# A change to a kernel

A Trainium2 kernel in raw Bass. Each change is traced through the code before it is run; then its result is given, and at the end why.

## The inputs

The reference program's inputs, by name, type and shape:

~~~text
x: float32 [32, 128, 128]
cond_512: float32 [32, 64]
L0_cond_k_aff_w: float32 [128, 64]
L0_cond_k_aff_b: float32 [128]
L0_cond_k_w: float32 [128, 128]
L0_cond_k_b: float32 [128]
L0_cond_o_aff_w: float32 [128, 64]
L0_cond_o_aff_b: float32 [128]
L0_cond_o_w: float32 [128, 128]
L0_cond_o_b: float32 [128]
L0_ffn_Wr: float32 [8, 128]
L0_ffn_br: float32 [8]
L0_ffn_W1: float32 [8, 512, 128]
L0_ffn_b1: float32 [8, 512]
L0_ffn_W2: float32 [8, 128, 512]
L0_ffn_b2: float32 [8, 128]
L0_ffn_ln_w: float32 [128]
L0_ffn_ln_b: float32 [128]
~~~

## The kernel

This version passes the check below. Parts that the changes do not touch are left out, as marked.

~~~python
import math
from contextlib import ExitStack
import concourse.bass as bass
from concourse import mybir
class Chain:
    def __init__(self, engine, sem):
        self.engine, self.sem, self.n = engine, sem, 0
    def __call__(self, ins):
        self.n += 1
        ins.then_inc(self.sem, 1)
        self.engine.wait_ge(self.sem, self.n)
def adaln_ffn(nc, x, xt, heads, small, w1s, w2t, norm, b2, out):
    f32, i32, u32, bf16 = mybir.dt.float32, mybir.dt.int32, mybir.dt.uint32, mybir.dt.bfloat16
    ALU, ACT, AX = mybir.AluOpType, mybir.ActivationFunctionType, mybir.AxisListType
    N, B, F = x.shape
    S = heads.shape[0]
    E, Q = w2t.shape[1], w2t.shape[2]
    FF = 128 * Q
    H = 16
    D = F // H
    J = 4
    C = B // J
    R = H // 2 + 1
    TOP = 2
    K = TOP * J * C + E - 1
    LISTS = C + 1
    CAP = C * J
    OFFSET = E * (E - 1) // 2
    W = F + 2
    NX, NB, NY = 24, 7, 8
    LEAD, AHEAD = 11, 67
    PLACES, START = 8, 2
    P = 3
    FILL = 12
    DEMOD_EPS, LN_EPS = 1e-8, 1e-12
    SCALE = 1.0 / math.sqrt(D)
    NOWHERE = 1.0
    FAR = 65536.0
    def known(r):
        return K if r == LISTS - 1 else TOP * J * (r + 1) - E + 1
    release = [min(r for r in range(LISTS) if n < known(r)) for n in range(K)]
    def home(n):
        r = release[n]
        return n - TOP * J * r + E - 1, r
    def chunk_of(r):
        return min(r, C - 1)
# ... lines 47 to 51 left out
    LAST = q
    TILES = E * CAP + E - 1
    xs = nc.dram_tensor("xs", (TILES * 128, W), f32, kind="Internal").ap()
    yd = nc.dram_tensor("yd", (C * 128 * J * TOP, F), f32, kind="Internal").ap()
    b2d = nc.dram_tensor("b2d", (E, P, F), bf16, kind="Internal").ap()
    with ExitStack() as ctx:
        def sb(name, shape, dt=f32):
            return ctx.enter_context(nc.sbuf_tensor(name, shape, dt))
        def pb(name):
            return ctx.enter_context(nc.psum_tensor(name, [128, 512], f32))
        def sem(name):
            return ctx.enter_context(nc.semaphore(name))
# ... lines 64 to 71 left out
        before = sb("before", [128, 128], bf16)
        ones_b = sb("ones_b", [128, 128], bf16)
# ... lines 74 to 84 left out
        pair = sb("pair", [128, 4 * J * H * H])
        kk = pair[:, 0:4 * J * F].rearrange("p (u j a f) -> p u j a f", u=2, j=J, a=2)
        prob = pair[:, 4 * J * F:8 * J * F].rearrange("p (u j h s) -> p u j h s", u=2, j=J, h=H)
        prod = sb("prod", [128, J, R, F])
        SF = sb("SF", [128, J, 2, H, H])
        mx, rs, rinv = sb("mx", [128, J, H]), sb("rs", [128, J, H]), sb("rinv", [128, J, H])
        av = sb("av", [128, J, H, F])
        lg, top = sb("lg", [128, J, E]), sb("top", [128, J, 8])
        topi = sb("topi", [128, J, 8], u32)
        gap, th = sb("gap", [128, 2, J, TOP]), sb("th", [128, 2, J, TOP])
        pick = sb("pick", [128, 2, TOP, J, E])
        picked = sb("picked", [128, 2, J, E], bf16)
        at2, at3 = sb("at2", [128, J, E]), sb("at3", [128, TOP, J, E])
        row_x = sb("row_x", [128, C, TOP, J], i32)
        region = sb("region", [128, E])
        base = sb("base", [128, C, E])
        ended = sb("ended", [128, E], i32)
        tiled = sb("tiled", [128, E], i32)
        full = sb("full", [128, LISTS + 1, E], i32)
        first = sb("first", [128, LISTS + 1, E])
        earlier = sb("earlier", [128, E, 2, E])
        counted = sb("counted", [128, E, 2 * E])
        tile_gap = sb("tile_gap", [128, 2, 1 + 2 * E])
        change = sb("change", [128, 2, 2 * E])
        chosen = sb("chosen", [128, 2, 2 * E])
        found = sb("found", [128, 2])
        slotno = sb("slotno", [128, LISTS, 2])
        slot_tab = sb("slot_tab", [128, LISTS, 2], i32)
        last_row = sb("last_row", [128, C, E], i32)
        last_tile = sb("last_tile", [128, C, E], i32)
        needed = sb("needed", [128, C])
        through = sb("through", [128, C], i32)
        W1B = FF + Q
        xg = sb("xg", [128, NX, W])
        yb = fill[:, :, :].rearrange("p r f -> p (r f)")[:, 0:NY * F].rearrange("p (n f) -> p n f", n=NY)
        b2_sb = sb("b2_sb", [E, F])
        b2s = sb("b2s", [E, P, F], bf16)
        b2r = [sb(f"b2r{n}", [E, F]) for n in range(2)]
        xgT = sb("xgT", [F, 2, 128])
        w1b = sb("w1b", [F, NB, W1B])
        h = sb("h", [128, 2, Q, 128])
        late = [pair[:, n:n + W1B] for n in range(0, 4 * J * H * H - W1B + 1, W1B)]
        flat = prod[:, :, :, :].rearrange("p j r f -> p (j r f)")
        late += [flat[:, n:n + W1B] for n in range(0, J * R * F - W1B + 1, W1B)]
        LATE = next(n for n in range(K) if chunk_of(release[n]) == C - 1)
        assert K - LATE <= NB + len(late)
        assert TOP * J * (C - 1) + E - 1 <= AHEAD < K - 1
        def up_weights(n):
            if LATE <= n < LATE + len(late):
                return late[n - LATE], None
            m = n if n < LATE else n - len(late)
            return w1b[:, m % NB], m - NB
        left = SF[:, :, :, :, :].rearrange("p j a h s -> p (j a h s)")
        holds = left[:, 0:C * LISTS * E].rearrange("p (c r e) -> p c r e", c=C, r=LISTS)
        shift = left[:, 1024:1024 + LISTS * E].rearrange("p (r e) -> p r e", e=E)
        slot_of = left[:, 1280:1280 + C * E].rearrange("p (c e) -> p c e", e=E)
        spare = kT[:, :, :].rearrange("p j n -> p (j n)")
        stats = spare[:, 0:6 * B].rearrange("p (b k) -> p b k", k=6)
        twice, var, y0, y1, nb = (spare[:, n * B:(n + 1) * B].unsqueeze(2) for n in range(7, 12))
        yg = av[:, :, :, :].rearrange("p j h f -> p (j h f)").rearrange("p (c j t f) -> p c j t f", c=C, j=J, t=TOP)
        res = yg[:, :, :, 1]
        pX, pO, pZ, pR, pG, pY = (pb(n) for n in ("pX", "pO", "pZ", "pR", "pG", "pY"))
        pH = [pb("pH0"), pb("pH1")]
        pOZ = [pO, pZ]
        pxg, py = pG[:, 0:128], pY[:, 0:F]
        plg = pR[:, 0:J * E].rearrange("p (j e) -> p j e", e=E)
        prank = pR[:, 32:32 + J * E].rearrange("p (j e) -> p j e", e=E)
        pcount = pR[:, 64:64 + E]
        def tiles(p):
            return p[:, :].rearrange("p (j n) -> p j n", j=J)
        summed = {C - 1: pX}
        def whole(c):
            return tiles(summed[c]) if c in summed else yg[:, c, :, 0]
        names = ["heads_in", "small_in", "norm_in", "b2_in", "b2_kept", "b2_placed", "w2_in", "filled", "fill_set", "one_set",
                 "const0", "const1", "squared", "b2_split", "style_ps", "style_ready", "dsum_ps", "std_ready",
                 "demod_ready", "xT_ready", "kT_ps", "kT_ready", "k_ps", "kk_ready", "s_ready", "dup_ready", "sf_ready",
                 "dif_ready", "prob_ready", "av_ready", "o_ps", "oT_ready", "z_ps", "zT_ready", "zt_ps", "z_ready",
                 "lg_ps", "gap_ready", "th_ready", "picked_ready", "rank_ps", "placed", "aimed", "weighed",
                 "slots_ready", "xg_ps", "xgT_ready", "h_ps", "h_ready", "y_ps", "y_ready",
                 "res_in", "x_shifted", "y_landed", "needs_ready", "dev_ready", "scaled", "sum_ps", "fin_ready", "out_done", "dve_chain"]
        s = {n: sem(n) for n in names}
        xT_in = [sem(f"xT_in{n}") for n in range(2)]
        scattered = [sem(f"scattered{c}") for c in range(C)]
        xg_in = [sem(f"xg_in{n}") for n in range(NX)]
        w1_in = [sem(f"w1_in{n}") for n in range(NX)]
        y_out = [sem(f"y_out{n}") for n in range(NY)]
        y_in = [sem(f"y_in{c}") for c in range(C)]
        FILLS = -(-TILES // FILL)
        with nc.Block() as block:
            @block.sync
            def _(sp):
                def load(dst, src, done):
                    sp.dma_start(dst, src).then_inc(done, 16)
# ... lines 178 to 194 left out
                def load_tokens(n):
                    p, r = home(n)
                    sp.wait_ge(s["slots_ready"], r + 1)
                    sp.wait_ge(scattered[chunk_of(r)], 16 * TOP * J)
                    if n >= NX:
                        sp.wait_ge(y_out[(n - NX) % NY], 16 * ((n - NX) // NY + 1))
                    tile = sp.value_load(slot_tab[p:p + 1, r, 1:2])
                    load(xg[:, n % NX], xs[bass.ds(tile * 128, 128), :], xg_in[n % NX])
                def load_weights(n):
                    p, r = home(n)
                    sp.wait_ge(s["slots_ready"], r + 1)
                    expert = sp.value_load(slot_tab[p:p + 1, r, 0:1])
                    weights, used = up_weights(n)
                    if used is None:
                        sp.wait_ge(s["s_ready"], C)
                        sp.wait_ge(s["av_ready"], C * J)
                    elif used >= 0:
                        sp.wait_ge(s["h_ready"], used + 1)
                    load(weights, w1s[bass.ds(expert * F, F), :], w1_in[n % NX])
                def results_in(c):
                    if c in until:
                        sp.wait_ge(s["y_landed"], until[c])
                    rows = yd[c * 128 * J * TOP:(c + 1) * 128 * J * TOP, :]
                    load(yg[:, c], rows.rearrange("(p j t) f -> p j t f", j=J, t=TOP), y_in[c])
                def store(c):
                    sp.wait_ge(s["fin_ready"], c + 1)
                    load(out[:, c * J:c * J + J], res[:, c], s["out_done"])
                until = {}
                def slots_needed():
                    sp.wait_ge(s["o_ps"], J * (C + 1))
                    sp.wait_ge(s["needs_ready"], 1)
                    for c0, c in ((0, C // 2 - 1), (C // 2, C - 2), (C - 1, C - 1)):
                        until[c0] = sp.value_load(through[0:1, c:c + 1], min_val=1, max_val=K)
# ... lines 228 to 247 left out
                for u in range(NY):
                    sp.wait_ge(y_out[u], 16 * len(range(u, K, NY)))
                sp.wait_ge(s["out_done"], 16 * C)
            @block.gpsimd
            def _(pool):
                GP = nc.gpsimd
# ... lines 254 to 285 left out
                def scatter(c, t, j):
                    if (t, j) == (0, 0):
                        pool.wait_ge(s["z_ready"], c + 1)
                        pool.wait_ge(s["weighed"], c + 1)
                        pool.wait_ge(s["aimed"], c + 1)
                        if c == 0:
                            pool.wait_ge(s["filled"], 16 * FILLS)
                    index = bass.IndirectOffsetOnAxis(ap=row_x[:, c, t, j:j + 1], axis=0)
                    GP.indirect_dma_start(xs, index, zrow[:, c * J + j, t, :], None).then_inc(scattered[c], 16)
                def results_out(n):
                    pool.wait_ge(s["y_ready"], n + 1)
                    index = bass.IndirectOffsetOnAxis(ap=xg[:, n % NX, F:F + 1].bitcast(i32), axis=0)
                    GP.indirect_dma_start(yd, index, yb[:, n % NY, :], None, bounds_check=C * 128 * J * TOP - 1,
                                          oob_is_err=False).then_inc(y_out[n % NY], 16)
                    if n == LATE:
                        for m in range(LATE - NY, LATE):
                            pool.wait_ge(y_out[m % NY], 16 * (m // NY + 1))
                        pool.sem_inc(s["y_landed"], LATE)
                    elif n > LATE + 1:
                        confirm(n - 2)
                def confirm(n):
                    pool.wait_ge(y_out[n % NY], 16 * (n // NY + 1))
                    pool.sem_inc(s["y_landed"], 1)
                def places(c, a, b):
                    for q in range(c * PLACES + a, c * PLACES + b):
                        if q - 1 in slot_at:
                            results_out(slot_at[q - 1])
# ... lines 313 to 327 left out
            def _(act):
                A = nc.scalar
                act.dma_start(x_in[:, 0], xt[:, 0:J]).then_inc(xT_in[0], 16)
                act.wait_ge(s["one_set"], 1)
                A.activation(one[:, :], one[:, :], ACT.Sqrt)
                def per_batch(c, dst, src, scales, which, bias, done):
                    for j in range(J):
                        b = c * J + j
                        last = A.activation(dst[:, j], src[:, j], ACT.Identity, scale=scales[:, which, b:b + 1],
                                            bias=bias)
                    last.then_inc(done, 1)
                def style_tokens(c):
                    act.wait_ge(xT_in[c % 2], 16 * (c // 2 + 1))
                    if c:
                        act.wait_ge(s["kT_ps"], c)
                    per_batch(c, xT, x_in[:, c % 2], style, 0, 0.0, s["xT_ready"])
                def load_tokens(c):
                    act.wait_ge(s["xT_ready"], c - 1)
                    act.dma_start(x_in[:, c % 2], xt[:, c * J:c * J + J]).then_inc(xT_in[c % 2], 16)
                def demod_keys(c):
                    act.wait_ge(s["kT_ps"], c + 1)
                    per_batch(c, kT, tiles(pX), demod, 0, cols[:, 1:2], s["kT_ready"])
                def keys(c):
                    act.wait_ge(s["k_ps"], c + 1)
                    if c >= 2:
                        act.wait_ge(s["av_ready"], (c - 1) * J)
                    A.copy(kk[:, c % 2], tiles(pX).unsqueeze(2).broadcast_to([128, J, 2, F])
                           ).then_inc(s["kk_ready"], 1)
                def mirror(c):
                    act.wait_ge(s["s_ready"], c + 1)
                    A.copy(SF[:, :, 1, :, 1:H - R + 1], SF[:, :, 0, :, 1:H - R + 1]).then_inc(s["dup_ready"], 1)
                    act.wait_ge(s["dup_ready"], c + 1)
                    whole = SF[:, :, :, :, :]
                    turned = bass.AP(tensor=whole.tensor, offset=whole.offset + R * H + H - R,
                                     ap=[list(whole.ap[0]), [2 * H * H, J], [H, H], [H - 1, H - R]])
                    A.copy(SF[:, :, 0, :, R:H], turned).then_inc(s["sf_ready"], 1)
                def exponent(c):
                    act.wait_ge(s["dif_ready"], c + 1)
                    A.activation(prob[:, c % 2], SF[:, :, 0], ACT.Exp, scale=SCALE).then_inc(s["prob_ready"], 1)
                def style_output(c, j):
                    act.wait_ge(s["o_ps"], J * c + J + j + 1)
                    b = c * J + j
                    A.activation(oT[:, j], tiles(pOZ[j % 2])[:, j], ACT.Identity, scale=style[:, 1, b:b + 1]
                                 ).then_inc(s["oT_ready"], 1)
                def demod_output(c):
                    act.wait_ge(s["z_ps"], c + 1)
                    per_batch(c, zT, tiles(pZ), demod, 1, cols[:, 3:4], s["zT_ready"])
                def outputs(c):
                    act.wait_ge(s["zt_ps"], c + 1)
                    A.copy(zrow[:, c * J:c * J + J, :, 0:F], tiles(pZ).unsqueeze(2).broadcast_to([128, J, TOP, F])
                           ).then_inc(s["z_ready"], 1)
                def route(c):
                    act.wait_ge(s["gap_ready"], c + 1)
                    A.activation(th[:, c % 2], gap[:, c % 2], ACT.Tanh, scale=0.5).then_inc(s["th_ready"], 1)
                def tokens_in(n):
                    act.wait_ge(s["xg_ps"], n + 1)
                    if n >= 2:
                        act.wait_ge(s["h_ps"], n - 1)
                    A.copy(xgT[:, n % 2], pxg).then_inc(s["xgT_ready"], 1)
                def hidden(n):
                    act.wait_ge(s["h_ps"], n + 1)
                    if n >= 2:
                        act.wait_ge(s["y_ps"], n - 1)
                    weights, _ = up_weights(n)
                    for q in range(Q):
                        last = A.activation(h[:, n % 2, q], pH[n % 2][:, 128 * q:128 * q + 128], ACT.Gelu,
                                            bias=weights[:, FF + q:FF + q + 1])
                    last.then_inc(s["h_ready"], 1)
                def results(n):
                    act.wait_ge(s["y_ps"], n + 1)
                    if n >= NY:
                        act.wait_ge(y_out[n % NY], 16 * (n // NY))
                    A.activation(yb[:, n % NY], py, ACT.Copy, scale=xg[:, n % NX, F + 1:F + 2]
                                 ).then_inc(s["y_ready"], 1)
                def places(c, a, b):
                    for q in range(c * PLACES + a, c * PLACES + b):
                        if q + 1 in slot_at:
                            tokens_in(slot_at[q + 1])
                        if q in slot_at:
                            hidden(slot_at[q])
                        if q - 1 in slot_at:
                            results(slot_at[q - 1])
                act.wait_ge(s["style_ready"], 1)
                style_tokens(0)
                act.wait_ge(s["style_ready"], 2)
                A.activation(dtmp[:, :, :], dsum[:, :, :], ACT.Sqrt).then_inc(s["std_ready"], 1)
                act.wait_ge(s["demod_ready"], 1)
                demod_keys(0)
                style_tokens(1)
                keys(0)
                load_tokens(2)
                act.wait_ge(s["const1"], 1)
                for c in range(C + 1):
                    if c:
                        style_output(c - 1, J - 1)
                    places(c, 0, 1)
                    if c:
                        demod_output(c - 1)
                    if c + 3 < C:
                        load_tokens(c + 3)
                    places(c, 1, 2)
                    if c:
                        outputs(c - 1)
                    if c < C:
                        mirror(c)
                    places(c, 2, 3)
                    if c:
                        route(c - 1)
                    places(c, 3, 4)
                    if c < C:
                        exponent(c)
                    places(c, 4, 6)
                    if c + 1 < C:
                        demod_keys(c + 1)
                    places(c, 6, 7)
                    if c + 1 < C:
                        keys(c + 1)
# ... lines 445 to 453 left out
                def scale_results(c):
                    act.wait_ge(s["dev_ready"], 1 + c // (C // 2))
                    for j in range(J):
                        b = c * J + j
                        last = A.activation(res[:, c, j], whole(c)[:, j], ACT.Identity, scale=y1[:, b], bias=nb[:, b])
                    last.then_inc(s["scaled"], 1)
# ... lines 460 to 462 left out
            def _(dve):
                V = nc.vector
                link = Chain(dve, s["dve_chain"])
                V.memset(one[:, :], 1.0).then_inc(s["one_set"], 1)
                dve.wait_ge(s["small_in"], 16)
                V.tensor_tensor(out=sq[:, 0], in0=kwT, in1=kwT, op=ALU.mult)
                V.tensor_tensor(out=sq[:, 1], in0=owT, in1=owT, op=ALU.mult).then_inc(s["squared"], 1)
                dve.wait_ge(s["style_ps"], 1)
                V.tensor_tensor(out=style[:, 0], in0=pO[:, 0:B], in1=cols[:, 0:1].broadcast_to([F, B]), op=ALU.add)
                link(V.tensor_tensor(out=style[:, 1], in0=pO[:, B:2 * B], in1=cols[:, 2:3].broadcast_to([F, B]),
                                     op=ALU.add))
                V.tensor_tensor(out=style2[:, :, :], in0=style[:, :, :], in1=style[:, :, :], op=ALU.mult
                                ).then_inc(s["style_ready"], 1)
                dve.wait_ge(s["dsum_ps"], 1)
                V.tensor_scalar(out=dsum[:, :, :], in0=pZ[:, 0:2 * B].rearrange("p (a b) -> p a b", a=2),
                                scalar1=DEMOD_EPS, scalar2=None, op0=ALU.add).then_inc(s["style_ready"], 1)
                dve.wait_ge(s["std_ready"], 1)
                def rsqrt(out_, v, sd, t):
                    link(V.reciprocal(sd, sd))
                    link(V.tensor_tensor(out=t, in0=sd, in1=v, op=ALU.mult))
                    link(V.tensor_tensor(out=t, in0=t, in1=sd, op=ALU.mult))
                    link(V.tensor_scalar(out=t, in0=t, scalar1=-0.5, scalar2=1.5, op0=ALU.mult, op1=ALU.add))
                    return V.tensor_tensor(out=out_, in0=t, in1=sd, op=ALU.mult)
                rsqrt(demod[:, :, :], dsum[:, :, :], dtmp[:, :, :], style2[:, :, :]).then_inc(s["demod_ready"], 1)
                def window(half, j0, nj, dist):
                    whole = kk[:, :, :, :, :]
                    return bass.AP(tensor=whole.tensor, offset=kk[:, half, j0].offset,
                                   ap=[list(whole.ap[0]), [2 * F, nj], [D, dist], [1, F]])
                def scores(c):
                    dve.wait_ge(s["kk_ready"], c + 1)
                    link(V.tensor_tensor(out=prod[:, :, :, :], in0=tiles(pX).unsqueeze(2).broadcast_to([128, J, R, F]),
                                         in1=window(c % 2, 0, J, R), op=ALU.mult))
                    V.tensor_reduce(out=SF[:, :, 0, :, 0:R].rearrange("p j h s -> p j s h"),
                                    in_=prod[:, :, :, :].rearrange("p j r (h d) -> p j r h d", d=D), axis=AX.X,
                                    op=ALU.add).then_inc(s["s_ready"], 1)
                def split_biases():
                    dve.wait_ge(s["b2_in"], 16)
                    link(V.tensor_copy(b2s[:, 0], b2_sb[:, :]))
                    link(V.tensor_tensor(out=b2r[0][:, :], in0=b2_sb[:, :], in1=b2s[:, 0], op=ALU.subtract))
                    link(V.tensor_copy(b2s[:, 1], b2r[0][:, :]))
                    link(V.tensor_tensor(out=b2r[1][:, :], in0=b2r[0][:, :], in1=b2s[:, 1], op=ALU.subtract))
                    V.tensor_copy(b2s[:, 2], b2r[1][:, :]).then_inc(s["b2_split"], 1)
                def less_max(c):
                    dve.wait_ge(s["sf_ready"], c + 1)
                    link(V.tensor_reduce(out=mx[:, :, :], in_=SF[:, :, 0], axis=AX.X, op=ALU.max))
                    V.tensor_tensor(out=SF[:, :, 0], in0=SF[:, :, 0],
                                    in1=mx[:, :, :].unsqueeze(3).broadcast_to([128, J, H, H]), op=ALU.subtract
                                    ).then_inc(s["dif_ready"], 1)
                def normalise(c):
                    dve.wait_ge(s["prob_ready"], c + 1)
                    p = prob[:, c % 2]
                    link(V.tensor_reduce(out=rs[:, :, :], in_=p, axis=AX.X, op=ALU.add))
                    link(V.reciprocal(rinv[:, :, :], rs[:, :, :]))
                    link(V.tensor_tensor(out=p, in0=p, in1=rinv[:, :, :].unsqueeze(3).broadcast_to([128, J, H, H]),
                                         op=ALU.mult))
                def attend(c, j):
                    dve.wait_ge(s["o_ps"], J * c + j + 1)
                    p = prob[:, c % 2, j].rearrange("p h s -> p s h").unsqueeze(3).broadcast_to([128, H, H, D])
                    v = window(c % 2, j, 1, H)
                    v = bass.AP(tensor=v.tensor, offset=v.offset, ap=[list(v.ap[0]), [D, H], [D, H], [1, D]])
                    V.tensor_tensor(out=av[:, j].rearrange("p s (h d) -> p s h d", d=D), in0=p, in1=v, op=ALU.mult
                                    ).then_inc(s["av_ready"], 1)
                def choose(c):
                    u = c % 2
                    dve.wait_ge(s["lg_ps"], c + 1)
                    if c == 0:
                        dve.wait_ge(s["norm_in"], 16)
                        dve.wait_ge(s["const1"], 1)
                    link(V.tensor_tensor(out=lg[:, :, :], in0=plg, in1=br_row.unsqueeze(1).broadcast_to([128, J, E]),
                                         op=ALU.add))
# ... lines 533 to 542 left out
                    link(V.tensor_tensor(out=pick[:, u],
                                         in0=topi[:, :, 0:TOP].rearrange("p j t -> p t j").unsqueeze(3).broadcast_to(bc),
                                         in1=iota_e[:, :].unsqueeze(1).unsqueeze(1).broadcast_to(bc), op=ALU.is_equal))
                    V.tensor_tensor(out=picked[:, u], in0=pick[:, u, 0], in1=pick[:, u, 1], op=ALU.add
                                    ).then_inc(s["picked_ready"], 1)
                def weigh(c):
                    dve.wait_ge(s["th_ready"], c + 1)
                    V.tensor_scalar(out=zrow[:, c * J:c * J + J, :, F + 1], in0=th[:, c % 2], scalar1=0.5, scalar2=0.5,
                                    op0=ALU.mult, op1=ALU.add).then_inc(s["weighed"], 1)
                def place(c):
                    u = c % 2
                    taken = base[:, c - 1] if c else region[:, :]
                    dve.wait_ge(s["rank_ps"], c + 1)
                    V.tensor_tensor(out=base[:, c], in0=pcount, in1=taken, op=ALU.add)
                    V.tensor_tensor(out=at2[:, :, :], in0=prank, in1=taken.unsqueeze(1).broadcast_to([128, J, E]),
                                    op=ALU.add).then_inc(s["placed"], 1)
                    dve.wait_ge(s["placed"], c + 1)
                    link(V.tensor_tensor(out=at3[:, :, :, :],
                                         in0=at2[:, :, :].unsqueeze(1).broadcast_to([128, TOP, J, E]), in1=pick[:, u],
                                         op=ALU.mult))
                    with nc.allow_low_precision(reason="whole numbers"):
                        V.tensor_reduce(out=row_x[:, c], in_=at3[:, :, :, :], axis=AX.X, op=ALU.add
                                        ).then_inc(s["aimed"], 1)
                def complete(c):
                    link(V.tensor_scalar(out=ended[:, :], in0=base[:, c], scalar1=0.0, scalar2=None, op0=ALU.add))
                    link(V.tensor_scalar(out=full[:, c + 1], in0=ended[:, :], scalar1=7, scalar2=None,
                                         op0=ALU.logical_shift_right))
                def complete_last():
                    link(V.tensor_scalar(out=ended[:, :], in0=base[:, C - 1], scalar1=127.0, scalar2=None,
                                         op0=ALU.add))
                    link(V.tensor_scalar(out=full[:, LISTS], in0=ended[:, :], scalar1=7, scalar2=None,
                                         op0=ALU.logical_shift_right))
                    link(V.tensor_scalar(out=tiled[:, :], in0=full[:, C - 1], scalar1=1.0, scalar2=None, op0=ALU.add))
                    link(V.tensor_tensor(out=full[:, C], in0=tiled[:, :], in1=full[:, LISTS], op=ALU.min))
                def list_slots(n):
                    u = n % 2
                    both = full[:, n:n + 2].rearrange("p a e -> p (a e)")
                    link(V.tensor_tensor(out=counted[:, :, :],
                                         in0=both.unsqueeze(1).broadcast_to([128, E, 2 * E]),
                                         in1=earlier[:, :, :, :].rearrange("p k a e -> p k (a e)"), op=ALU.mult))
                    link(V.tensor_reduce(out=first[:, n + 1], in_=counted[:, :, :], axis=AX.X, op=ALU.add))
                    V.tensor_tensor(out=tile_gap[:, 1 - u, 1:1 + E], in0=full[:, n], in1=first[:, n + 1],
                                    op=ALU.subtract)
                    link(V.tensor_tensor(out=tile_gap[:, u, 1 + E:1 + 2 * E], in0=full[:, n], in1=first[:, n + 1],
                                         op=ALU.subtract))
                    link(V.tensor_tensor(out=change[:, 1], in0=tile_gap[:, u, 1:1 + 2 * E],
                                         in1=tile_gap[:, u, 0:2 * E], op=ALU.subtract))
                    since = first[:, n:n + 2].rearrange("p a e -> p (a e)").unsqueeze(1).broadcast_to([128, 2, 2 * E])
                    link(V.scalar_tensor_tensor(out=chosen[:, :, :], in0=since, scalar=slotno[:, n, 1:2],
                                                in1=change[:, :, :], op0=ALU.is_le, op1=ALU.mult))
# ... lines 593 to 616 left out
                def shift_residual(c):
                    if c == 0:
                        dve.wait_ge(s["res_in"], 16)
                    V.tensor_tensor(out=xall[:, c * J:c * J + J], in0=xall[:, c * J:c * J + J],
                                    in1=lnb.unsqueeze(1).broadcast_to([128, J, F]), op=ALU.add
                                    ).then_inc(s["x_shifted"], 1)
                def total(c):
                    b = c * J
                    if c in summed:
                        dve.wait_ge(s["sum_ps"], 1 + list(summed).index(c))
                    else:
                        dve.wait_ge(y_in[c], 16)
                        dve.wait_ge(s["z_ready"], c + 1)
                        link(V.tensor_tensor(out=yg[:, c, :, 0], in0=yg[:, c, :, 0], in1=yg[:, c, :, 1], op=ALU.add))
                        link(V.tensor_tensor(out=yg[:, c, :, 0], in0=yg[:, c, :, 0], in1=zrow[:, b:b + J, 0, 0:F],
# ... lines 632 to 651 left out
                def finish(c):
                    dve.wait_ge(s["scaled"], c + 1)
                    link(V.tensor_tensor(out=res[:, c], in0=res[:, c], in1=lnw.unsqueeze(1).broadcast_to([128, J, F]),
                                         op=ALU.mult))
                    dve.wait_ge(s["x_shifted"], c + 1)
                    V.tensor_tensor(out=res[:, c], in0=res[:, c], in1=xall[:, c * J:c * J + J], op=ALU.add
                                    ).then_inc(s["fin_ready"], 1)
                def combine():
                    for c0 in range(0, C, C // 2):
                        for c in range(c0, c0 + C // 2):
                            last = total(c)
                        link(last)
                        inverse_deviations(c0, c0 + C // 2)
                    for c in range(C):
                        finish(c)
# ... lines 667 to 692 left out
            def _(pe):
                PE = nc.tensor
                def transpose(dst, src, n=128):
                    return PE.transpose(dst, src, ident[0:n, 0:n])
                pe.wait_ge(s["heads_in"], 16)
                PE.matmul(pO[:, 0:B], affT[:, 0], condT, start=True, stop=True)
                PE.matmul(pO[:, B:2 * B], affT[:, 1], condT, start=True, stop=True).then_inc(s["style_ps"], 1)
                def project(c):
                    pe.wait_ge(s["xT_ready"], c + 1)
                    if c:
                        pe.wait_ge(s["s_ready"], c)
                    PE.matmul(pX[:, :], kwT, xT[:, :, :].rearrange("p j n -> p (j n)"), start=True, stop=True
                              ).then_inc(s["kT_ps"], 1)
                def keys(c):
                    pe.wait_ge(s["kT_ready"], c + 1)
                    for j in range(J):
                        last = transpose(tiles(pX)[:, j], kT[:, j])
                    last.then_inc(s["k_ps"], 1)
                def gather_heads(c, j):
                    if J * c + j >= 2:
                        pe.wait_ge(s["oT_ready"], J * c + j - 1)
                    if c and j == 1:
                        pe.wait_ge(s["z_ready"], c)
                    pe.wait_ge(s["av_ready"], J * c + j + 1)
                    for d in range(H):
                        last = PE.matmul(tiles(pOZ[j % 2])[:, j], av[:, j, d], ident[:, :], start=d == 0, stop=d == H - 1,
                                         is_transpose=True)
                    last.then_inc(s["o_ps"], 1)
                def project_out(c):
                    pe.wait_ge(s["oT_ready"], J * c + J)
                    if c:
                        pe.wait_ge(s["z_ready"], c)
                    PE.matmul(pZ[:, :], owT, oT[:, :, :].rearrange("p j n -> p (j n)"), start=True, stop=True
                              ).then_inc(s["z_ps"], 1)
                def outputs(c):
                    pe.wait_ge(s["zT_ready"], c + 1)
                    if c:
                        pe.wait_ge(s["placed"], c)
                    for j in range(J):
                        last = PE.matmul(plg[:, j], zT[:, j], wrT, start=True, stop=True)
                    last.then_inc(s["lg_ps"], 1)
                    for j in range(J):
                        last = transpose(tiles(pZ)[:, j], zT[:, j])
                    last.then_inc(s["zt_ps"], 1)
                def ranks(c):
                    u = c % 2
                    pe.wait_ge(s["picked_ready"], c + 1)
                    PE.matmul(prank, before[:, :], picked[:, u], start=True, stop=False)
                    for j in range(J - 1):
                        PE.matmul(prank[:, j + 1:J], ones_b[:, :],
                                  picked[:, u, j:j + 1].broadcast_to([128, J - 1 - j, E]), start=False,
                                  stop=j == J - 2)
                    for j in range(J):
                        last = PE.matmul(pcount, ones_b[:, :], picked[:, u, j], start=j == 0, stop=j == J - 1)
                    last.then_inc(s["rank_ps"], 1)
                expert_of = {}
                def tokens_in(n):
                    p, c = home(n)
                    pe.wait_ge(xg_in[n % NX], 16 * (n // NX + 1))
                    if n:
                        pe.wait_ge(s["xgT_ready"], n)
                    transpose(pxg, xg[:, n % NX, 0:F]).then_inc(s["xg_ps"], 1)
                    expert_of[n] = nc.values_load(slot_tab[p:p + 1, c, 0:1], (mybir.EngineType.PE,), min_val=0, max_val=E - 1,
                                              skip_runtime_bounds_check_because="worked out from counts")
                def up(n):
                    u = n % 2
                    weights, _ = up_weights(n)
                    pe.wait_ge(s["xgT_ready"], n + 1)
                    pe.wait_ge(w1_in[n % NX], 16 * (n // NX + 1))
                    if n >= 2:
                        pe.wait_ge(s["h_ready"], n - 1)
                    for q in range(Q):
                        last = PE.matmul(pH[u][:, 128 * q:128 * q + 128], weights[:, 128 * q:128 * q + 128],
                                         xgT[:, u], start=True, stop=True)
                    last.then_inc(s["h_ps"], 1)
                def down(n):
                    u, expert = n % 2, expert_of.pop(n)
                    if n == 0:
                        pe.wait_ge(s["b2_placed"], 16)
                        pe.wait_ge(s["w2_in"], 16)
                    pe.wait_ge(s["h_ready"], n + 1)
                    if n:
                        pe.wait_ge(s["y_ready"], n)
                    w = w2T[:, :, :, :].rearrange("p e q f -> p (e q f)")
                    for q in range(Q):
                        PE.matmul(py, h[:, u, q], w[:, bass.ds(expert * (Q * F) + q * F, F)], start=q == 0, stop=False)
                    bias = b2p[:, :, :].rearrange("p e f -> p (e f)")
                    PE.matmul(py, ones_b[:, :], bias[:, bass.ds(expert * F, F)], start=False, stop=True
                              ).then_inc(s["y_ps"], 1)
                def places(c, a, b):
                    for q in range(c * PLACES + a, c * PLACES + b):
                        if q + 1 in slot_at:
                            tokens_in(slot_at[q + 1])
                        if q in slot_at:
                            up(slot_at[q])
                        if q - 1 in slot_at:
                            down(slot_at[q - 1])
                pe.wait_ge(s["small_in"], 16)
                pe.wait_ge(s["squared"], 1)
                pe.wait_ge(s["style_ready"], 1)
                PE.matmul(pZ[:, 0:B], sq[:, 0], style2[:, 0], start=True, stop=True)
                PE.matmul(pZ[:, B:2 * B], sq[:, 1], style2[:, 1], start=True, stop=True).then_inc(s["dsum_ps"], 1)
                project(0)
                pe.wait_ge(s["const1"], 1)
                keys(0)
                pe.sem_inc(s["o_ps"], J)
                for c in range(C + 1):
                    if c:
# ... lines 801 to 823 left out
                def sums(c):
                    pe.wait_ge(y_in[c], 16)
                    for n, part in enumerate((yg[:, c, :, 0], yg[:, c, :, 1], zrow[:, c * J:c * J + J, 0, 0:F])):
                        last = PE.matmul(tiles(summed[c]), ident[:, :], part, start=n == 0, stop=n == 2)
                    last.then_inc(s["sum_ps"], 1)
                pe.wait_ge(s["s_ready"], C)
                pe.wait_ge(s["z_ready"], C)
                for c in summed:
                    sums(c)
def kernel(**inputs):
# ... lines 834 to 839 left out
    E, FF, F = W1.shape
# ... lines 841 to 855 left out
    for name, a in laid.items():
        a = _np.ascontiguousarray(a)
        arrays[f"in_{name}_dram"] = a
        args.append(nc.dram_tensor(f"in_{name}_dram", a.shape, _mybir.dt.from_np(a.dtype), kind="ExternalInput").ap())
    B, N, _ = x.shape
    y = nc.dram_tensor("out_dram", (N, B, F), _mybir.dt.float32, kind="ExternalOutput").ap()
# ... lines 862 to 865 left out
~~~

## The check

Each version is built for the chip and then run in the instruction-level simulator with its race detector on. The run must end, and the outputs must be finite and agree with the reference within bounds. A version can fail by a data race, a semaphore race, a deadlock, NaN or inf, wrong values, a read of memory that it has not written, or a refusal by the build. The simulator fills memory that was never written with NaN and refuses most reads of bytes that still belong to an earlier tile.

## Change 1, to the kernel above

~~~diff
--- before.py
+++ after.py
@@ -97,7 +97,7 @@
         at2, at3 = sb("at2", [128, J, E]), sb("at3", [128, TOP, J, E])
         row_x = sb("row_x", [128, C, TOP, J], i32)
         region = sb("region", [128, E])
-        base = sb("base", [128, C, E])
+        base = sb("base", [128, C, E], i32)
         ended = sb("ended", [128, E], i32)
         tiled = sb("tiled", [128, E], i32)
         full = sb("full", [128, LISTS + 1, E], i32)
@@ -157,7 +157,7 @@
             return tiles(summed[c]) if c in summed else yg[:, c, :, 0]
         names = ["heads_in", "small_in", "norm_in", "b2_in", "b2_kept", "b2_placed", "w2_in", "filled", "fill_set", "one_set",
                  "const0", "const1", "squared", "b2_split", "style_ps", "style_ready", "dsum_ps", "std_ready",
-                 "demod_ready", "xT_ready", "kT_ps", "kT_ready", "k_ps", "kk_ready", "s_ready", "dup_ready", "sf_ready",
+                 "demod_ready", "xT_ready", "kT_ps", "kT_ready", "k_ps", "kk_ready", "own_ready", "s_ready", "dup_ready", "sf_ready",
                  "dif_ready", "prob_ready", "av_ready", "o_ps", "oT_ready", "z_ps", "zT_ready", "zt_ps", "z_ready",
                  "lg_ps", "gap_ready", "th_ready", "picked_ready", "rank_ps", "placed", "aimed", "weighed",
                  "slots_ready", "xg_ps", "xgT_ready", "h_ps", "h_ready", "y_ps", "y_ready",
@@ -353,6 +353,8 @@
                         act.wait_ge(s["av_ready"], (c - 1) * J)
                     A.copy(kk[:, c % 2], tiles(pX).unsqueeze(2).broadcast_to([128, J, 2, F])
                            ).then_inc(s["kk_ready"], 1)
+                    act.wait_ge(s["kk_ready"], c + 1)
+                    A.activation(prod[:, :, 0], kk[:, c % 2, :, 0], ACT.Square).then_inc(s["own_ready"], 1)
                 def mirror(c):
                     act.wait_ge(s["s_ready"], c + 1)
                     A.copy(SF[:, :, 1, :, 1:H - R + 1], SF[:, :, 0, :, 1:H - R + 1]).then_inc(s["dup_ready"], 1)
@@ -426,10 +428,10 @@
                     if c + 3 < C:
                         load_tokens(c + 3)
                     places(c, 1, 2)
-                    if c:
-                        outputs(c - 1)
                     if c < C:
                         mirror(c)
+                    if c:
+                        outputs(c - 1)
                     places(c, 2, 3)
                     if c:
                         route(c - 1)
@@ -484,14 +486,15 @@
                     link(V.tensor_scalar(out=t, in0=t, scalar1=-0.5, scalar2=1.5, op0=ALU.mult, op1=ALU.add))
                     return V.tensor_tensor(out=out_, in0=t, in1=sd, op=ALU.mult)
                 rsqrt(demod[:, :, :], dsum[:, :, :], dtmp[:, :, :], style2[:, :, :]).then_inc(s["demod_ready"], 1)
-                def window(half, j0, nj, dist):
+                def window(half, j0, nj, dist, r0=0):
                     whole = kk[:, :, :, :, :]
-                    return bass.AP(tensor=whole.tensor, offset=kk[:, half, j0].offset,
+                    return bass.AP(tensor=whole.tensor, offset=kk[:, half, j0].offset + r0 * D,
                                    ap=[list(whole.ap[0]), [2 * F, nj], [D, dist], [1, F]])
                 def scores(c):
                     dve.wait_ge(s["kk_ready"], c + 1)
-                    link(V.tensor_tensor(out=prod[:, :, :, :], in0=tiles(pX).unsqueeze(2).broadcast_to([128, J, R, F]),
-                                         in1=window(c % 2, 0, J, R), op=ALU.mult))
+                    link(V.tensor_tensor(out=prod[:, :, 1:R], in0=tiles(pX).unsqueeze(2).broadcast_to([128, J, R - 1, F]),
+                                         in1=window(c % 2, 0, J, R - 1, 1), op=ALU.mult))
+                    dve.wait_ge(s["own_ready"], c + 1)
                     V.tensor_reduce(out=SF[:, :, 0, :, 0:R].rearrange("p j h s -> p j s h"),
                                     in_=prod[:, :, :, :].rearrange("p j r (h d) -> p j r h d", d=D), axis=AX.X,
                                     op=ALU.add).then_inc(s["s_ready"], 1)
@@ -564,8 +567,7 @@
                         V.tensor_reduce(out=row_x[:, c], in_=at3[:, :, :, :], axis=AX.X, op=ALU.add
                                         ).then_inc(s["aimed"], 1)
                 def complete(c):
-                    link(V.tensor_scalar(out=ended[:, :], in0=base[:, c], scalar1=0.0, scalar2=None, op0=ALU.add))
-                    link(V.tensor_scalar(out=full[:, c + 1], in0=ended[:, :], scalar1=7, scalar2=None,
+                    link(V.tensor_scalar(out=full[:, c + 1], in0=base[:, c], scalar1=7, scalar2=None,
                                          op0=ALU.logical_shift_right))
                 def complete_last():
                     link(V.tensor_scalar(out=ended[:, :], in0=base[:, C - 1], scalar1=127.0, scalar2=None,
~~~

### Trace

**Step 1. The hunks.**
- `base` [128, C, E] goes from f32 to i32; same bytes.
- `names` gains `own_ready`, one more semaphore.
- ACT `keys(c)` waits for its own `kk_ready`, then writes `prod[:, :, 0]` as the Square of `kk[:, c % 2, :, 0]` and increments `own_ready`.
- In the ACT main loop, `mirror(c)` moves ahead of `outputs(c - 1)`.
- `window` gains `r0`; `scores` multiplies only rows 1 to R-1 of `prod`, then waits for `own_ready` before the reduce.
- `complete(c)` shifts `base[:, c]` directly and no longer goes through `ended`.

**Step 2. Who writes `base`, and as what?**
`V.tensor_tensor(out=base[:, c], in0=pcount, in1=taken, op=ALU.add)`. At c=0, `taken` is `region`, f32. At c=1 it is `base[:, 0]`, i32, and at c=C-1 `base[:, C-2]`. Only one input is in PSUM, and that stays so. The Trainium skill's VectorE page says integers are converted and computed in fp32, exact below 2^24. These values are row numbers in a table of `TILES * 128` rows. The asserts relate the sizes: with J=4 and TOP=2, E=8 and C=8 would give 63 <= 67 < 70, so TILES would be 263 and rows about 33,700. Counts and offsets are whole numbers, so storing them as i32 loses nothing. Is the mixed-dtype form legal? `tile_gap` already subtracts f32 `first` from i32 `full`, and fp32 conversion on each stream is what the page describes. The output is SBUF, so the PSUM write-width rule does not apply.

**Step 3. Readers of `base`.**
`at2` adds `prank` (f32, PSUM) to the i32 broadcast; it is converted on read, the output is f32, and `row_x` comes out the same. `complete_last` adds 127.0 to `base[:, C - 1]` and writes i32 `ended`; `tiled` has the same form. Further readers may lie in the left-out part of `list_slots` and after it (`last_row`, `needed`); they are not guessed at.

**Step 4. The direct shift.**
Would a logical shift see f32 bits? In raw-bit mode the bits pass unconverted. `base` is now i32 and `full` is i32, with the immediate 7. A count of 300 gives 2, as `ended` did. The dtype hunk is what closes this.
Removing the copy also removes one `link`. Is the write of `base[:, c]` complete before the shift? It has no increment of its own, but the next VectorE instruction, `at2`, carries `placed`, and `dve.wait_ge(s["placed"], c + 1)` follows. VectorE is strict FIFO, and the old `ended` instruction read the same bytes at the same point. `Chain.n` is counted per call, so one link fewer shifts no constant. `ended` is still written in `complete_last` before it is read there.

**Step 5. The first row of the products.**
`prod` is [128, J, R, F] and `kk` is (u, j, a, f). Both ACT operands are [128, J, F]. The old row r=0 was pX times `kk` at shift 0, and `kk` is an f32 copy of pX, so the row is k squared. Square computes the same value up to rounding. The ScalarE page lists `Square` with a budget of 1 ULP and says cheap functions fill the sets; table loads are inserted before activations that need them. Operands are SBUF and legal for ACT.
RAW on `kk`: the copy increments `kk_ready` to c+1 and `act.wait_ge(s["kk_ready"], c + 1)` stands before the Square. Only that copy increments it, once per chunk.

**Step 6. Can the Square overwrite `prod[:, :, 0]` while the reduce of chunk c-1 reads it?**
This is the access that needs a chain. For c=1, `keys(1)` waits `k_ps >= 2`. PE `keys(1)` waits `kT_ready >= 2`, from ACT `demod_keys(1)`, which waits `kT_ps >= 2`. PE `project(1)` gives that after `pe.wait_ge(s["s_ready"], 1)`, and `s_ready` 1 is the completion of the reduce of chunk 0. The same holds for c=4 with `s_ready` 4 and for C-1. At c=0 there is no earlier product. Ordered.
The multiply on VectorE writes rows 1 to 8 while ACT writes row 0: disjoint bytes. The multiply reads `kk` beside the Square, two reads. pX is read by VectorE only after `kk_ready`, when the ACT copy is done, and the Square does not touch pX, so no bank meeting arises.

**Step 7. Reuse of these bytes afterwards.**
`late` weights land in `pair` and `prod` after `s_ready >= C` and `av_ready >= C * J`. The last reduce waits `own_ready >= C`, so `s_ready` C covers the last Square, both its write of `prod` and its read of `kk`. Rewriting `kk[:, c % 2]` in `keys(c + 2)` waits for `av_ready >= (c + 1) * J`, which follows chunk c's scores and hence its Square. Covered.

**Step 8. The reduce and the window.**
`prod[:, :, 1:R]` has R-1 = 8 rows; the broadcast has R-1 and `window(c % 2, 0, J, R - 1, 1)` has [2F, J], [D, 8], [1, F], starting at D. Row r starts at r*D, so row 8 starts at 8D = F/2 and ends at 1.5F, inside 2F. All steps stay within the partition. `attend` calls with four arguments, so r0=0. The reduce reads all R rows after `link` (rows 1 to 8) and `own_ready` (row 0).
Can VectorE hang on `own_ready`? The Square follows the copy directly on ACT with only a self-wait, so it needs nothing from VectorE.

**Step 9. The swap on ACT.**
Now `z_ready` c comes after `mirror(c)`, which waits `s_ready >= c + 1`. Does `scores(c)` depend on `z_ready` c? Its `kk_ready` c+1 comes from ACT's previous trip. VectorE's main order is left out, but its printed waits are `o_ps`, `lg_ps`, `rank_ps`, `th_ready` and the like; only `total` waits `z_ready`, at the end. For c=1: `z_ready` 1 holds back PE `gather_heads(1, 1)` and `project_out(1)`, and pool's scatter of chunk 0. `gather_heads(1, 1)` needs `av_ready` 6, which already lies after `scores(1)`. `lg_ps` 1 needs `zT_ready` 1, from `demod_output(0)`, still ahead of `mirror(1)`. Work on `attend(0, j)` needs `o_ps` up to 4, given by the initial `sem_inc` of J. In a middle trip, c=4, `style_output(3, 3)` needs `gather_heads(3, 3)`, behind `gather_heads(3, 1)`, whose `z_ready` 3 came in the trip before. At c=C there is no mirror.
Through the scattered tokens: ACT `places(c, 1, 2)` ran before `outputs(c - 1)` already, and its place relative to both moved calls is unchanged. No printed cycle appears. PE writes to pZ still wait for `z_ready`, so the later copy is not overwritten.

**Step 10. Semaphores.**
The printed lists give roughly 60 names plus 24+24+8+2 and three groups of size C or less, under the 256 on the core, of which some are reserved. `own_ready` has one incrementer and one kind of waiter. `mirror` still finds only its own SF bytes.

**Step 11. Weighing.**
No printed line gives a fault. The riskiest new access is ACT's write of `prod[:, :, 0]` against the previous reduce, closed by `pe.wait_ge(s["s_ready"], c)` in `project`. What remains open is an unseen reader of i32 `base` and VectorE's unseen order around `scores(c)`. The forecast is a pass.

Verdict before the run: it passes the check (chance of passing: 86 in 100).

### Result

The version passed the check. It also gave the right result on a Trainium2 chip.

## Why change 1 passed

A near version failed with a data race:

~~~text
PsumBankConflict: PSUM bank conflict (core 0): DVE READ(pX) and the earlier Activation READ(pX) both use PSUM bank 0, partitions 0-31, and nothing orders them: the earlier instruction is Activation instruction #17 and engine DVE is only synchronized with Activation instructions through #16.
Prior Instruction I-2385 : ACT Activation out=[dt.float32@prod_set:[[4608, 128], [1152, 4], [1, 128]]] in=[dt.float32@pX_set:[[512, 128], [1, 512]], 0, 1, 0] func=ActivationFunctionType.Square  update:S[own_ready]++1
[cut]
~~~

From that version to this one (the hunks that bear on the fault; 5 others are left out):

~~~diff
--- before.py
+++ after.py
@@ -354,5 +354,6 @@
                     A.copy(kk[:, c % 2], tiles(pX).unsqueeze(2).broadcast_to([128, J, 2, F])
                            ).then_inc(s["kk_ready"], 1)
-                    A.activation(prod[:, :, 0], tiles(pX), ACT.Square).then_inc(s["own_ready"], 1)
+                    act.wait_ge(s["kk_ready"], c + 1)
+                    A.activation(prod[:, :, 0], kk[:, c % 2, :, 0], ACT.Square).then_inc(s["own_ready"], 1)
                 def mirror(c):
                     act.wait_ge(s["s_ready"], c + 1)
~~~

The change could most easily have broken at the new Square in ACT `keys(c)`. VectorE starts `scores(c)` after `dve.wait_ge(s["kk_ready"], c + 1)` and reads pX there.

In the near version the Square also read `tiles(pX)` and came after the copy that increments `kk_ready`. VectorE's wait therefore covered Activation only through #16, the copy. The Square, #17, could still be reading bank 0 while VectorE read it, which is the pair the message names. `own_ready` is waited for only after the multiply, too late to order them.

Here the Square reads `kk[:, c % 2, :, 0]`, behind `act.wait_ge(s["kk_ready"], c + 1)`. The last ACT read of pX in `keys(c)` is then the copy, which `kk_ready` covers. The Square meets the multiply only in SBUF: both read `kk`, and they write row 0 and rows 1 to 8 of `prod`. The reduce waits for `own_ready`.

The deciding rule is in the message and in the Trainium skill's PSUM page: two engines may not touch one bank and quadrant at once, two reads included. Row 0 is not overwritten under the previous reduce, because `pe.wait_ge(s["s_ready"], c)` in `project` leads through `kT_ps`, `kT_ready` and `k_ps` to `keys(c)`.

The trace in hindsight. The forecast was right. Step 6 decided it: it found that the Square does not touch pX and that `s_ready` orders the write of `prod` row 0.

Step 10 is false in "three groups of size C or less": the printed lists give two, `scattered` and `y_in`. The names come to 62, so the total is 62 + 58 + 2C, and the conclusion stands.

Steps 3, 4 and 9 rested partly on left-out lines: further readers of `base`, where `complete(c)` is called, and VectorE's main order. The pass settles these for the simulated run, and the right result on the chip agrees.

To carry over. When an added instruction follows the one whose semaphore frees a PSUM bank to another engine, check whether it still touches that bank, even only to read; taking its operand from the SBUF copy, behind a wait on that copy, removes the conflict.
